# A change to a kernel

A Trainium2 kernel in Tile. Each change is traced through the code before it is run; then its result is given, and at the end why.

## The reference

~~~python
import numpy as np
import jax
import jax.numpy as jnp
def _softmax(x, axis=-1):
    return jax.nn.softmax(x, axis=axis)
def _gelu(x):
    return jax.nn.gelu(x, approximate=True)
def _silu(x):
    return jax.nn.silu(x)
def _sigmoid(x):
    return jax.nn.sigmoid(x)
def _layernorm(x, axis=-1, eps=1e-05):
    m = jnp.mean(x, axis=axis, keepdims=True)
    v = jnp.var(x, axis=axis, keepdims=True)
    return (x - m) / jnp.sqrt(v + eps)
def _scatter_add(tgt, idx, src, axis=0):
    return tgt.at[idx].add(src)
def _segment_sum(src, seg, n):
    return jax.ops.segment_sum(src, seg, n)
kernel_name = 'mk_seq_postln_d1_jaxref_r4_b56138'
def setup_inputs(seed: int=0):
    np.random.seed(seed)
    _w = jnp.asarray
    def _L0_attn_setup():
        import jax, jax.numpy as jnp
        import numpy as np
        import math
        D_MODEL = 512
        NUM_HEADS = 16
        HEAD_DIM = D_MODEL // NUM_HEADS
        key = jax.random.key(seed)
        k_x, k_wqkv, k_bqkv, k_wo, k_bo = jax.random.split(key, 5)
        B, S = (2, 512)
        scale = 1.0 / math.sqrt(D_MODEL)
        return {'x': jax.random.normal(k_x, (B, S, D_MODEL), dtype=jnp.float32), 'w_qkv': jax.random.normal(k_wqkv, (3 * D_MODEL, D_MODEL), dtype=jnp.float32) * scale, 'b_qkv': jax.random.normal(k_bqkv, (3 * D_MODEL,), dtype=jnp.float32) * 0.01, 'w_out': jax.random.normal(k_wo, (D_MODEL, D_MODEL), dtype=jnp.float32) * scale, 'b_out': jax.random.normal(k_bo, (D_MODEL,), dtype=jnp.float32) * 0.01}
    _L0_attn_in = _L0_attn_setup()
    def _L0_ffn_setup():
        import jax, jax.numpy as jnp
        import numpy as np
        ZERO_POINT = 128.0
        def _dequant(wq, scale):
            return (wq.astype(jnp.float32) - ZERO_POINT) * scale[:, None]
        key = jax.random.key(seed)
        ks = jax.random.split(key, 7)
        H, I = (512, 2048)
        B, S = (2, 512)
        hidden_state = jax.random.normal(ks[0], (B, S, H), dtype=jnp.float32)
        gate_w = jax.random.randint(ks[1], (I, H), 0, 64, dtype=jnp.int32)
        up_w = jax.random.randint(ks[2], (I, H), 0, 64, dtype=jnp.int32)
        down_w = jax.random.randint(ks[3], (H, I), 0, 64, dtype=jnp.int32)
        gate_scale = jax.random.uniform(ks[4], (I,), dtype=jnp.float32) * 0.02
        up_scale = jax.random.uniform(ks[5], (I,), dtype=jnp.float32) * 0.02
        down_scale = jax.random.uniform(ks[6], (H,), dtype=jnp.float32) * 0.02
        return {'hidden_state': hidden_state, 'gate_w': gate_w, 'gate_scale': gate_scale, 'up_w': up_w, 'up_scale': up_scale, 'down_w': down_w, 'down_scale': down_scale}
    _L0_ffn_in = _L0_ffn_setup()
    _d = {'L0_attn_x': _L0_attn_in['x'], 'L0_attn_w_qkv': _L0_attn_in['w_qkv'], 'L0_attn_b_qkv': _L0_attn_in['b_qkv'], 'L0_attn_w_out': _L0_attn_in['w_out'], 'L0_attn_b_out': _L0_attn_in['b_out'], 'L0_ffn_gate_w': _L0_ffn_in['gate_w'], 'L0_ffn_gate_scale': _L0_ffn_in['gate_scale'], 'L0_ffn_up_w': _L0_ffn_in['up_w'], 'L0_ffn_up_scale': _L0_ffn_in['up_scale'], 'L0_ffn_down_w': _L0_ffn_in['down_w'], 'L0_ffn_down_scale': _L0_ffn_in['down_scale']}
    _x0 = _d['L0_attn_x']
    _d['L0_attn_x'] = jax.random.normal(jax.random.fold_in(jax.random.key(seed), 1), (4, 512, 512), dtype=_x0.dtype)
    del _x0
    return _d
def reference(L0_attn_x, L0_attn_w_qkv, L0_attn_b_qkv, L0_attn_w_out, L0_attn_b_out, L0_ffn_gate_w, L0_ffn_gate_scale, L0_ffn_up_w, L0_ffn_up_scale, L0_ffn_down_w, L0_ffn_down_scale):
    def _L0_attn_ref(x, w_qkv, b_qkv, w_out, b_out):
        import jax, jax.numpy as jnp
        import numpy as np
        import math
        D_MODEL = 512
        NUM_HEADS = 16
        HEAD_DIM = D_MODEL // NUM_HEADS
        B, S, D = x.shape
        H, Hd = (NUM_HEADS, HEAD_DIM)
        qkv = jnp.einsum('bsd,ed->bse', x, w_qkv) + b_qkv
        qkv = qkv.reshape(B, S, 3, H, Hd)
        q = jnp.transpose(qkv[:, :, 0], (0, 2, 1, 3))
        k = jnp.transpose(qkv[:, :, 1], (0, 2, 1, 3))
        v = jnp.transpose(qkv[:, :, 2], (0, 2, 1, 3))
        scores = jnp.einsum('bhqd,bhkd->bhqk', q, k) / math.sqrt(Hd)
        causal = jnp.triu(jnp.full((S, S), -jnp.inf, dtype=scores.dtype), k=1)
        scores = scores + causal[None, None]
        attn = jax.nn.softmax(scores, axis=-1)
        out = jnp.einsum('bhqk,bhkd->bhqd', attn, v)
        out = jnp.transpose(out, (0, 2, 1, 3)).reshape(B, S, D)
        return jnp.einsum('bsd,ed->bse', out, w_out) + b_out
    def _L0_ffn_ref(hidden_state, gate_w, gate_scale, up_w, up_scale, down_w, down_scale):
        import jax, jax.numpy as jnp
        import numpy as np
        ZERO_POINT = 128.0
        def _dequant(wq, scale):
            return (wq.astype(jnp.float32) - ZERO_POINT) * scale[:, None]
        Wg = _dequant(gate_w, gate_scale)
        Wu = _dequant(up_w, up_scale)
        Wd = _dequant(down_w, down_scale)
        g = jnp.einsum('bsh,ih->bsi', hidden_state, Wg)
        u = jnp.einsum('bsh,ih->bsi', hidden_state, Wu)
        h = jax.nn.silu(g) * u
        return jnp.einsum('bsi,hi->bsh', h, Wd)
    x = L0_attn_x
    x = _layernorm(x + _L0_attn_ref(x, L0_attn_w_qkv, L0_attn_b_qkv, L0_attn_w_out, L0_attn_b_out), axis=-1)
    x = _layernorm(x + _L0_ffn_ref(x, L0_ffn_gate_w, L0_ffn_gate_scale, L0_ffn_up_w, L0_ffn_up_scale, L0_ffn_down_w, L0_ffn_down_scale), axis=-1)
    return x
_drawn_inputs = setup_inputs
def setup_inputs(seed=0):
    import zlib
    import numpy as np
    out = dict(_drawn_inputs(seed))
    spreads = {}
    factors = {}
    for name, (base, spread) in spreads.items():
        noise = np.random.default_rng([zlib.crc32(name.encode()), seed]).standard_normal(out[name].shape)
        drawn = base * np.exp(spread * noise) if base else spread * noise
        out[name] = jnp.asarray(drawn.astype(out[name].dtype))
    for name, factor in factors.items():
        out[name] = (out[name] * factor).astype(out[name].dtype)
    return out
~~~

## The kernel

This version passes the check below. Lines that stand in the diff are not repeated here, as marked.

~~~python
import math
from contextlib import ExitStack
import concourse.bass as bass
import concourse.tile as tile
from concourse import mybir
from concourse.bass import ts
from concourse.masks import make_identity
from concourse._compat import with_exitstack
F32 = mybir.dt.float32
F32R = mybir.dt.float32r
I32 = mybir.dt.int32
AF = mybir.ActivationFunctionType
ALU = mybir.AluOpType
AX = mybir.AxisListType
PSUM = bass.MemoryType.PSUM
EPS = 1e-5
# ... lines 17 to 29 stand in the diff
    b_out: bass.AP,
    gate_wT: bass.AP,
    gate_s: bass.AP,
    up_wT: bass.AP,
    up_s: bass.AP,
    down_wT: bass.AP,
    down_s: bass.AP,
    out: bass.AP,
):
    nc = tc.nc
    P = 128
    B, D, S = xT.shape
    FF = gate_wT.shape[1]
    HD = 32
    NDC = D // P
# ... lines 45 to 121 stand in the diff
            out=sel[96:100], in_=sel[96:100], compare_op=ALU.not_equal, fill=1.0, base=-r,
            pattern=[[-1, 2], [0, S]], channel_multiplier=1,
# ... lines 124 to 454 stand in the diff
    from concourse.bass_utils import run_bass_kernel_spmd
    a = {k: np.asarray(v) for k, v in inputs.items()}
# ... lines 457 to 469 stand in the diff
        "gate_s": a["L0_ffn_gate_scale"].reshape(FF // 128, 128).T,
        "up_wT": a["L0_ffn_up_w"].T,
        "up_s": a["L0_ffn_up_scale"].reshape(FF // 128, 128).T,
        "down_wT": a["L0_ffn_down_w"].T,
        "down_s": a["L0_ffn_down_scale"].reshape(1, D),
    }
    nc = bacc.Bacc("TRN2", target_bir_lowering=False, num_devices=1)
    arrays, args = {}, []
    for name, v in laid.items():
        v = np.ascontiguousarray(v)
        arrays[f"in_{name}_dram"] = v
        args.append(
            nc.dram_tensor(
                f"in_{name}_dram", v.shape, mybir.dt.from_np(v.dtype), kind="ExternalInput"
# ... lines 484 to 490 stand in the diff
~~~

## The check

Each version is built for the chip and then run in the instruction-level simulator with its race detector on. The run must end, and the outputs must be finite and agree with the reference within bounds. A version can fail by a data race, a semaphore race, a deadlock, NaN or inf, wrong values, a read of memory that it has not written, or a refusal by the build. The simulator fills memory that was never written with NaN and refuses most reads of bytes that still belong to an earlier tile. Tile gives a tile its slot at its first write; tiles of one tag take their slots in the order in which the code first writes them, while other ready work may be reordered; a deadlock over slots is found when the kernel is built.

## Change 1, to the kernel above

~~~diff
--- before.py
+++ after.py
@@ -17,13 +17,26 @@
 ZERO_POINT = 128.0
 MASKED = -3.0e38
 HI, LO = 0, 1
+NBA, NBF = 5, 3
+NKT = 3
+TLS = True
+NQ = 2
+NU = 69
+GROUP = 4
+PREFETCH = 6
+BACKLOG = 12.0
+CENG = "d"
+SLOT = "Q T0 | S0 S1 a3 V | e T1 | S2 | T2 A0 | S3 A1 | T3 M | A2"
+PHI = ("act", "act", "act", "act")
+PLO = ("pool", "pool", "pool", "pool")
 @with_exitstack
 def tile_attention_ffn_postln(
     ctx: ExitStack,
     tc: tile.TileContext,
     x: bass.AP,
     xT: bass.AP,
-    w_qkvT: bass.AP,
+    w_qkT: bass.AP,
+    w_vT: bass.AP,
     b_qk: bass.AP,
     b_v: bass.AP,
     w_outT: bass.AP,
@@ -45,77 +58,117 @@
     NFC = FF // P
     NT = S // P
     NP = D // (2 * HD)
+    NPAIR = B * NP
     QSCALE = 1.0 / math.sqrt(HD)
+    HALF = P // 2
+    DR = bass.MemoryType.DRAM
     const = ctx.enter_context(tc.tile_pool(name="const", bufs=1))
     small = ctx.enter_context(tc.tile_pool(name="small", bufs=4))
-    ps2 = ctx.enter_context(tc.tile_pool(name="ps2", bufs=2, space=PSUM))
-    ps1 = ctx.enter_context(tc.tile_pool(name="ps1", bufs=4, space=PSUM))
-    dram = ctx.enter_context(tc.tile_pool(name="dram", bufs=1, space=bass.MemoryType.DRAM))
-    def bank(name):
-        return ps1.tile([P, S], F32, tag="b1", name=name)
-    def banks2(name):
-        return ps2.tile([P, 2, S], F32, tag="b2", name=name)
+    work = ctx.enter_context(tc.tile_pool(name="work", bufs=2))
+    ps = ctx.enter_context(tc.tile_pool(name="ps", bufs=1, space=PSUM))
+    dram = ctx.enter_context(tc.tile_pool(name="dram", bufs=1, space=DR))
+    def bank(name, fill=False):
+        return ps.tile([P, S], F32, tag="f" if fill else "a", name=name, bufs=NBF if fill else NBA)
+    def u(name, dt=F32R):
+        return work.tile([P, S], dt, tag="u", name=name, bufs=NU)
     ident = const.tile([P, P], F32, name="ident")
     make_identity(nc, ident)
     ident_r = const.tile([P, P], F32R, name="ident_r")
     nc.vector.tensor_copy(ident_r, ident)
-    mask = const.tile([P, 2, P], F32, name="mask")
+    mask = const.tile([P, S], F32, name="mask")
     nc.gpsimd.memset(mask, 0.0)
     nc.gpsimd.affine_select(
-        out=mask, in_=mask, compare_op=ALU.is_ge, fill=MASKED, base=0,
-        pattern=[[0, 2], [-1, P]], channel_multiplier=1,
+        out=mask[:, S - P :], in_=mask[:, S - P :], compare_op=ALU.is_ge, fill=MASKED, base=0,
+        pattern=[[-1, P]], channel_multiplier=1,
     )
-    eps = const.tile([P, NT], F32, name="eps")
+    eps = const.tile([P, 1], F32, name="eps")
     nc.gpsimd.memset(eps, EPS)
-    neghalf = const.tile([P, NT], F32, name="neghalf")
+    neghalf = const.tile([P, 1], F32, name="neghalf")
     nc.gpsimd.memset(neghalf, -0.5)
-    def wtile(pool, name, **kw):
-        return pool.tile([P, 4, D], F32R, tag="w", name=name, **kw)
-    def u4(name):
-        return const.tile([P, 2, S], F32R, tag="u4", name=name, bufs=17)
-    def stage(name, dt=F32):
-        return const.tile([P, S], dt, tag="stage", name=name, bufs=4)
-    def split(hi, lo, src, hi_eng="pool", lo_eng="pool"):
-        if hi_eng == "pool":
-            nc.gpsimd.tensor_scalar(hi, src, 1.0, 1.0, ALU.mult, ALU.mult)
-        elif hi_eng == "dve":
-            nc.vector.tensor_copy(hi, src)
-        else:
-            nc.scalar.copy(hi, src)
-        if lo_eng == "pool":
-            nc.gpsimd.tensor_tensor(lo, src, hi.bitcast(F32), ALU.subtract)
-        else:
-            nc.vector.tensor_tensor(lo, src, hi.bitcast(F32), ALU.subtract)
-    p1 = tc.tile_pool(name="p1", bufs=2)
-    w1 = p1.__enter__()
-    q_dram = dram.tile([B, NDC, 2, P, S], F32, name="q_dram")
-    k_dram = dram.tile([B, NDC, 2, P, S], F32, name="k_dram")
+    q_dram = dram.tile([B, NDC, 3 * P, S], F32, name="q_dram")
+    k_dram = dram.tile([B, NDC, 3 * P, S], F32, name="k_dram")
+    v_dram = dram.tile([B, NT * 2, P, D], F32, name="v_dram")
+    w_dram = dram.tile([3 * NFC, P, S], F32, name="w_dram")
     x1_dram = dram.tile([B * S, D], F32, name="x1_dram")
     bqk_sb = const.tile([P, 2 * NDC], F32, name="bqk_sb")
-    bv_sb = const.tile([HD, D // HD], F32, name="bv_sb")
-    bo_sb = w1.tile([P, D], F32, name="bo_sb", bufs=1)
-    wqkv = {}
-    def load_w(t, c, src, tiles):
-        s = stage(f"ws_{t}_{c}")
+    bv_sb = const.tile([P, D], F32, name="bv_sb")
+    bo_sb = const.tile([P, D], F32, name="bo_sb")
+    ds_sb = const.tile([P, D], F32, name="ds_sb")
+    gs_sb = const.tile([P, NFC], F32, name="gs_sb")
+    us_sb = const.tile([P, NFC], F32, name="us_sb")
+    gh_sb = const.tile([P, NFC], F32, name="gh_sb")
+    gu_sb = const.tile([P, NFC], F32, name="gu_sb")
+    def to_hi(eng, hi, src):
+        if eng == "pool":
+            nc.gpsimd.tensor_scalar(hi, src, 1.0, 1.0, ALU.mult, ALU.mult)
+        elif eng == "dve":
+            nc.vector.tensor_copy(hi, src)
+        else:
+            nc.scalar.copy(hi, src)
+    def to_lo(eng, lo, src, hi):
+        e = nc.gpsimd if eng == "pool" else nc.vector
+        e.tensor_tensor(lo, src, hi.bitcast(F32), ALU.subtract)
+    def split(name, src, hi_eng, lo_eng):
+        hi, lo = u(f"{name}_hi"), u(f"{name}_lo")
+        to_hi(hi_eng, hi, src)
+        to_lo(lo_eng, lo, src, hi)
+        return hi, lo
+    PAIRS = ((HI, HI), (HI, LO), (LO, HI))
+    ws, xs, done = {}, {}, set()
+    def load_w(t, c, src, engs):
+        s = u(f"ws_{t}_{c}", F32)
         nc.sync.dma_start(s, src)
-        split(tiles[HI][:, c, :], tiles[LO][:, c, :], s, "dve", "dve" if t == 0 else "pool")
-    def weights(t):
-        tiles = [wtile(const, f"wqkv{t}_{h}", bufs=6) for h in (HI, LO)]
-        wqkv[t] = tiles
-        return tiles
-    xs = {}
-    def load_x(b, c, engs=("pool", "pool")):
-        s = stage(f"xs_{b}_{c}")
+        ws[t, c] = split(f"w_{t}_{c}", s, *engs)
+    def load_x(b, c, engs):
+        s = u(f"xs_{b}_{c}", F32)
         nc.sync.dma_start(s, xT[b, ts(c, P), :])
-        t = u4(f"xT_{b}_{c}")
-        split(t[:, HI, :], t[:, LO, :], s, *engs)
-        xs[b, c] = t
-    NKT = 3
-    k_tiles = []
+        xs[b, c] = split(f"x_{b}_{c}", s, *engs)
+    def qk_unit(b, t, hg):
+        a = bank(f"qk_{b}_{t}_{hg}", True)
+        n = 0
+        for c in range(NDC):
+            for hw, hx in PAIRS:
+                nc.tensor.matmul(
+                    a, ws[t, c][hw][:, ts(hg, P)], xs[b, c][hx],
+                    start=(n == 0), stop=(n == 3 * NDC - 1),
+                )
+                n += 1
+        hi, lo = u(f"qkh_{b}_{t}_{hg}"), u(f"qkl_{b}_{t}_{hg}")
+        bias = bqk_sb[:, t * NDC + hg : t * NDC + hg + 1]
+        nc.scalar.activation(hi, a, AF.Identity, bias=bias)
+        nc.vector.scalar_tensor_tensor(lo, a, bias, hi.bitcast(F32), ALU.add, ALU.subtract)
+        done.add(("qk", b, t, hg))
+        dst = (q_dram, k_dram)[t][b, hg].rearrange("(i p) s -> p i s", p=P)
+        twice = hi.bitcast(F32).unsqueeze(1).to_broadcast([P, 2, S])
+        if t == 0:
+            nc.sync.dma_start(dst[:, 0::2, :], twice)
+            nc.sync.dma_start(dst[:, 1, :], lo.bitcast(F32))
+        else:
+            nc.sync.dma_start(dst[:, 0:2, :], twice)
+            nc.sync.dma_start(dst[:, 2, :], lo.bitcast(F32))
+    def v_unit(b, tt):
+        a = bank(f"v_{b}_{tt}", True)
+        n = 0
+        for c in range(NDC):
+            for hx, hw in PAIRS:
+                nc.tensor.matmul(
+                    a, xs[b, c][hx][:, ts(tt, P)], ws[2, c][hw],
+                    start=(n == 0), stop=(n == 3 * NDC - 1),
+                )
+                n += 1
+        v = u(f"v_{b}_{tt}", F32)
+        nc.vector.tensor_tensor(v, a, bv_sb, ALU.add)
+        for l, part in enumerate(split(f"v_{b}_{tt}", v, "act", "pool")):
+            nc.sync.dma_start(v_dram[b, 2 * tt + l], part.bitcast(F32))
+        done.add(("v", b, tt))
+    k_tiles, v_tiles = [], []
     for i in range(NKT):
-        kt = w1.tile([P, 2, S], F32R, name=f"kstack{i}", bufs=1)
-        k_tiles.append(kt)
-    sel = w1.tile([P, 2, S], F32, tag="p", name="sel")
+        k_tiles.append(const.tile([P, 2, S], F32R, name=f"kstack{i}"))
+    for i in range(2):
+        vt = const.tile([P, 2, 2 * NT, HALF], F32R, name=f"vpair{i}")
+        nc.gpsimd.memset(vt.bitcast(F32), 0.0)
+        v_tiles.append(vt)
+    sel = work.tile([P, 2, S], F32, tag="p", name="sel")
     nc.gpsimd.memset(sel[96:100], 0.0)
     for r in (0, 2):
         nc.gpsimd.affine_select(
@@ -124,331 +177,362 @@
         )
     for kt in k_tiles:
         nc.gpsimd.tensor_scalar(kt[96:100], sel[96:100], 1.0, 1.0, ALU.mult, ALU.mult)
-    MM_US = 0.216
-    def qk_unit(b, t, hg):
-        ps = bank(f"qk_{b}_{t}_{hg}")
-        n = 0
-        for c in range(NDC):
-            for hw, hx in ((HI, HI), (HI, LO), (LO, HI)):
-                nc.tensor.matmul(
-                    ps, wqkv[t][hw][:, c, ts(hg, P)], xs[b, c][:, hx, :],
-                    start=(n == 0), stop=(n == 3 * NDC - 1),
-                )
-                n += 1
-        st = u4(f"qks_{b}_{t}_{hg}")
-        bias = bqk_sb[:, t * NDC + hg : t * NDC + hg + 1]
-        nc.scalar.activation(st[:, HI, :], ps, AF.Identity, bias=bias)
-        nc.vector.scalar_tensor_tensor(
-            st[:, LO, :], ps, bias, st[:, HI, :].bitcast(F32), ALU.add, ALU.subtract
+    spread_f = const.tile([8, 4, HD], F32, name="spread_f")
+    nc.gpsimd.memset(spread_f, 0.0)
+    for r in (0, 4):
+        nc.gpsimd.affine_select(
+            out=spread_f, in_=spread_f, compare_op=ALU.not_equal, fill=1.0, base=-r,
+            pattern=[[-1, 4], [0, HD]], channel_multiplier=1,
         )
-        dst = (q_dram, k_dram)[t][b, hg]
-        nc.sync.dma_start(dst.rearrange("l p s -> p l s"), st.bitcast(F32))
-    vs = {}
-    def v_unit(b, tt):
-        ps = bank(f"v_{b}_{tt}")
-        n = 0
-        for c in range(NDC):
-            for hx, hw in ((HI, HI), (HI, LO), (LO, HI)):
-                nc.tensor.matmul(
-                    ps, xs[b, c][:, hx, ts(tt, P)], wqkv[2][hw][:, c, :],
-                    start=(n == 0), stop=(n == 3 * NDC - 1),
-                )
-                n += 1
-        v = u4(f"v_{b}_{tt}").rearrange("p l s -> p (l s)").rearrange(
-            "p (h l d) -> p h l d", l=2, d=HD
-        )
-        ps3 = ps.rearrange("p (h d) -> p h d", d=HD)
-        nc.scalar.copy(v[:, :, HI, :], ps3)
-        nc.vector.tensor_tensor(v[:, :, LO, :], ps3, v[:, :, HI, :].bitcast(F32), ALU.subtract)
-        vs[b, tt] = v
-    qst, kst = {}, {}
+    spread = const.tile([8, 4, HD], F32R, name="spread")
+    nc.gpsimd.tensor_scalar(spread, spread_f, 1.0, 1.0, ALU.mult, ALU.mult)
+    qst, kst, vst = {}, {}, {}
     def load_qk(t):
         b, hp = divmod(t, NP)
-        hg, r0 = hp // 2, (hp % 2) * 2 * HD
-        q = w1.tile([P, 2, S], F32R, tag="qstack", name=f"qst_{t}", bufs=2)
+        need({("qk", b, i, hp // 2) for i in (0, 1)})
+        hg, r0 = hp // 2, (hp % 2) * 2
+        q = work.tile([P, 2, S], F32R, tag="qstack", name=f"qst_{t}", bufs=NQ)
         k = k_tiles[t % NKT]
-        for dst, src, parts in ((q, q_dram, (HI, LO, HI)), (k, k_dram, (HI, HI, LO))):
-            for i, h in enumerate(parts):
-                nc.sync.dma_start(
-                    dst[i * HD : (i + 1) * HD].bitcast(F32),
-                    src[b, hg, h, r0 : r0 + 2 * HD, :].rearrange("(j d) s -> d j s", j=2),
-                )
+        for dst, src in ((q, q_dram), (k, k_dram)):
+            nc.sync.dma_start(
+                dst[0:96].bitcast(F32),
+                src[b, hg].rearrange("(r h) s -> r h s", h=4)[:, r0 : r0 + 2, :],
+            )
         qst[t], kst[t] = q, k
-    nmax, tot = {}, {}
+    def load_v(t):
+        b, hp = divmod(t, NP)
+        need({("v", b, tt) for tt in range(NT)})
+        v = v_tiles[t % 2]
+        for j in range(2):
+            h = 2 * hp + j
+            nc.sync.dma_start(
+                v[:, j].bitcast(F32)[:, :, j * HD : (j + 1) * HD],
+                v_dram[b, :, :, h * HD : (h + 1) * HD].rearrange("c p d -> p c d"),
+            )
+        vst[t] = v
+    mx, tot, rt = {}, {}, {}
     def s_unit(t, qt):
         n = (qt + 1) * P
         if qt == 0:
-            nmax[t] = small.tile([P, NT, 2], F32, tag="nmax", name=f"nmax_{t}")
+            mx[t] = small.tile([P, NT, 2], F32, tag="mx", name=f"mx_{t}")
             tot[t] = small.tile([P, NT, 2], F32, tag="tot", name=f"tot_{t}")
         if qt < 2:
-            sc = bank(f"sc_{t}_{qt}")[:, : 2 * n].rearrange("p (j n) -> p j n", j=2)
-        else:
-            sc = banks2(f"sc_{t}_{qt}")[:, :, :n]
+            a = bank(f"sc_{t}_{qt}")
+            sc = [a[:, j * n : (j + 1) * n] for j in range(2)]
+        else:
+            sc = [bank(f"sc_{t}_{qt}_{j}")[:, :n] for j in range(2)]
         for j in range(2):
             nc.tensor.matmul(
-                sc[:, j, :], qst[t][0:96, j, ts(qt, P)], kst[t][0:96, j, :n],
-                start=True, stop=True,
-            )
-        nc.vector.tensor_tensor(sc[:, :, ts(qt, P)], sc[:, :, ts(qt, P)], mask, ALU.add)
-        nm = nmax[t][:, qt, :]
-        nc.vector.tensor_reduce(nm, sc, AX.X, ALU.max, negate=True)
+                sc[j], qst[t][0:96, j, ts(qt, P)], kst[t][0:96, j, :n], start=True, stop=True
+            )
+        for j in range(2):
+            nc.vector.tensor_tensor_reduce(
+                sc[j], sc[j], mask[:, S - n :], 1.0, MASKED, ALU.add, ALU.max,
+                mx[t][:, qt, j : j + 1],
+            )
         nms = small.tile([P, 2], F32, tag="nms", name=f"nms_{t}_{qt}")
-        nc.vector.tensor_scalar(nms, nm, QSCALE, None, ALU.mult)
+        nc.vector.tensor_scalar(nms, mx[t][:, qt, :], -QSCALE, None, ALU.mult)
         for j in range(2):
             nc.scalar.activation(
-                sc[:, j, :], sc[:, j, :], AF.Exp, bias=nms[:, j : j + 1], scale=QSCALE,
+                sc[j], sc[j], AF.Exp, bias=nms[:, j : j + 1], scale=QSCALE,
                 accum_out=tot[t][:, qt, j : j + 1],
             )
-    def lse_unit(t):
-        ln = small.tile([P, NT, 2], F32, tag="ln", name=f"ln_{t}")
-        nc.scalar.activation(ln, tot[t], AF.Ln)
-        a = small.tile([P, NT, 2], F32, tag="lse", name=f"lse_{t}")
-        nc.vector.scalar_tensor_tensor(a, ln, -1.0 / QSCALE, nmax[t], ALU.mult, ALU.add)
-        ahl = small.tile([P, NT, 2, 2], F32R, tag="lsehl", name=f"lsehl_{t}")
-        nc.vector.tensor_copy(ahl[:, :, HI, :], a)
-        nc.vector.tensor_tensor(ahl[:, :, LO, :], a, ahl[:, :, HI, :].bitcast(F32), ALU.subtract)
-        ps = bank(f"lset_{t}")
+    def rows(name, hl, k):
+        a = bank(name)
         for qt in range(NT):
-            nc.tensor.transpose(
-                ps[0:4, ts(qt, P)].bitcast(F32R),
-                ahl[:, qt, :, :].rearrange("p l j -> p (l j)"), ident_r,
-            )
-        for j in range(2):
-            nc.scalar.copy(qst[t][96:100, j, :], ps[0:4, :])
-    pT = {}
+            nc.tensor.transpose(a[0:k, ts(qt, P)].bitcast(F32R), hl[:, qt], ident_r)
+        return a
+    def max_unit(t):
+        hl = small.tile([P, NT, 2, 2], F32R, tag="mhl", name=f"mhl_{t}")
+        nc.vector.tensor_scalar(hl[:, :, HI, :], mx[t], -1.0, None, ALU.mult)
+        nc.vector.scalar_tensor_tensor(
+            hl[:, :, LO, :], mx[t], -1.0, hl[:, :, HI, :].bitcast(F32), ALU.mult, ALU.subtract
+        )
+        a = rows(f"mrow_{t}", hl.rearrange("p t l j -> p t (l j)"), 4)
+        for j in range(2):
+            nc.scalar.copy(qst[t][96:100, j, :], a[0:4, :])
+    pT, avs = {}, {}
     def st_unit(t, kc):
         n = S - kc * P
         if kc >= 2:
-            st = bank(f"st_{t}_{kc}")[:, : 2 * n].rearrange("p (j n) -> p j n", j=2)
-        else:
-            st = banks2(f"st_{t}_{kc}")[:, :, :n]
+            a = bank(f"st_{t}_{kc}")
+            st = [a[:, j * n : (j + 1) * n] for j in range(2)]
+        else:
+            st = [bank(f"st_{t}_{kc}_{j}")[:, :n] for j in range(2)]
+        p = work.tile([P, 2, S], F32, tag="p", name=f"p_{t}_{kc}")[:, :, :n]
         for j in range(2):
             nc.tensor.matmul(
-                st[:, j, :], kst[t][0:100, j, ts(kc, P)], qst[t][0:100, j, kc * P :],
+                st[j], kst[t][0:100, j, ts(kc, P)], qst[t][0:100, j, kc * P :],
                 start=True, stop=True,
             )
-        p = w1.tile([P, 2, S], F32, tag="p", name=f"p_{t}_{kc}")[:, :, :n]
-        nc.scalar.activation(p, st, AF.Exp, scale=QSCALE)
+        if kc >= 2:
+            nc.scalar.activation(
+                p, a[:, : 2 * n].rearrange("p (j n) -> p j n", j=2), AF.Exp, scale=QSCALE
+            )
+        else:
+            for j in range(2):
+                nc.scalar.activation(p[:, j, :], st[j], AF.Exp, scale=QSCALE)
         nc.gpsimd.affine_select(
             out=p[:, :, :P], in_=p[:, :, :P], compare_op=ALU.is_ge, fill=0.0, base=0,
             pattern=[[0, 2], [1, P]], channel_multiplier=-1,
         )
-        hl = w1.tile([P, 2, 2, n], F32R, tag=f"pT{kc}", name=f"pT_{t}_{kc}", bufs=1)
-        split(hl[:, HI], hl[:, LO], p, "dve", "pool")
+        hl = work.tile([P, 2, 2, n], F32R, tag=f"pT{kc}", name=f"pT_{t}_{kc}", bufs=1)
+        to_hi(PHI[kc], hl[:, HI], p)
+        to_lo(PLO[kc], hl[:, LO], p, hl[:, HI])
         pT[t, kc] = hl
-    oT = {}
-    oT_f = {}
-    def av_unit(t, j):
-        b, hp = divmod(t, NP)
-        h = 2 * hp + j
-        hg = h // 4
-        av = bank(f"av_{t}_{j}")
-        n = 0
-        for kc in range(NT):
+    def av_unit(t, kc):
+        if kc == 0:
+            avs[t] = bank(f"av_{t}")
+        hl = pT.pop((t, kc))
+        for j in range(2):
             for l in (HI, LO):
                 nc.tensor.matmul(
-                    av[0:64, kc * P :],
-                    vs[b, kc][:, h, :, :].rearrange("p l d -> p (l d)"),
-                    pT[t, kc][:, l, j, :],
-                    start=(n == 0), stop=(n == 2 * NT - 1),
+                    avs[t][:, kc * P :], vst[t][:, j, 2 * kc : 2 * kc + 2, :].rearrange("p l d -> p (l d)"), hl[:, l, j, :],
+                    start=(kc == j == l == 0), stop=(kc == NT - 1 and j == l == 1),
                 )
-                n += 1
-        low = w1.tile([HD, S], F32, tag="vlow", name=f"vlow_{t}_{j}")
-        nc.scalar.copy(low, av[HD : 2 * HD, :])
-        if h % 4 == 0:
-            oT_f[b, hg] = w1.tile([P, S], F32, tag="oTf", name=f"oTf_{b}_{hg}")
+    oT, oT_f = {}, {}
+    def end_unit(t):
+        b, hp = divmod(t, NP)
+        hg, odd = hp // 2, hp % 2
+        a = avs.pop(t)
+        low = u(f"vlow_{t}", F32)
+        nc.scalar.copy(low[0:HALF], a[HALF:P, :])
+        if not odd:
+            oT_f[b, hg] = u(f"oTf_{b}_{hg}", F32)
+            rt[b, hg] = small.tile([P, NT, 4], F32, tag="rt", name=f"rt_{b}_{hg}")
         o = oT_f[b, hg]
-        r = (h % 4) * HD
-        nc.vector.scalar_tensor_tensor(
-            o[r : r + HD, :], av[0:HD, :], bv_sb[:, h : h + 1], low, ALU.add, ALU.add
+        nc.vector.tensor_tensor(
+            o[odd * HALF : (odd + 1) * HALF], a[0:HALF, :], low[0:HALF], ALU.add
         )
-        if h % 4 == 3:
-            t4 = u4(f"oT_{b}_{hg}")
-            split(t4[:, HI, :], t4[:, LO, :], o)
-            oT[b, hg] = t4
+        r = rt[b, hg]
+        nc.vector.reciprocal(r[:, :, 2 * odd : 2 * odd + 2], tot[t])
+        if odd:
+            hl = small.tile([P, NT, 2, 4], F32R, tag="rhl", name=f"rhl_{b}_{hg}")
+            nc.vector.tensor_copy(hl[:, :, HI, :], r)
+            nc.vector.tensor_tensor(
+                hl[:, :, LO, :], r, hl[:, :, HI, :].bitcast(F32), ALU.subtract
+            )
+            a = rows(f"rrow_{t}", hl.rearrange("p t l j -> p t (l j)"), 8)
+            r8 = u(f"r8_{t}")
+            nc.scalar.copy(r8[0:8], a[0:8, :])
+            nc.tensor.matmul(
+                a, spread.rearrange("r h d -> r (h d)"), r8[0:8], start=True, stop=True
+            )
+            nc.vector.tensor_tensor(o, a, o, ALU.mult)
+            oT[b, hg] = split(f"oT_{b}_{hg}", o, "pool", "pool")
     def layernorm(tag, dst, src):
         st = small.tile([P, 6], F32, tag="st", name=f"st_{tag}")
         nc.vector.bn_stats(st, src)
         mv = small.tile([P, 2], F32, tag="mv", name=f"mv_{tag}")
         nc.vector.bn_aggr(mv, st)
         var = small.tile([P, 1], F32, tag="var", name=f"var_{tag}")
-        nc.gpsimd.tensor_tensor(var, mv[:, 1:2], eps[:, 0:1], ALU.add)
+        nc.gpsimd.tensor_tensor(var, mv[:, 1:2], eps, ALU.add)
         rstd = small.tile([P, 1], F32, tag="rstd", name=f"rstd_{tag}")
-        nc.gpsimd.tensor_tensor(rstd, var, neghalf[:, 0:1], ALU.pow)
+        nc.gpsimd.tensor_tensor(rstd, var, neghalf, ALU.pow)
         nc.vector.tensor_scalar(dst, src, mv[:, 0:1], rstd, ALU.subtract, ALU.mult)
+    X1 = {}
     def out_unit(b, tt):
-        xt = w1.tile([P, D], F32, tag="xres", name=f"xres_{b}_{tt}")
-        nc.sync.dma_start(xt, x[ts(b * NT + tt, P), :])
-        nc.gpsimd.tensor_tensor(xt, xt, bo_sb, ALU.add)
-        ps = bank(f"op_{b}_{tt}")
+        t = u(f"xres_{b}_{tt}", F32)
+        nc.sync.dma_start(t, x[ts(b * NT + tt, P), :])
+        nc.gpsimd.tensor_tensor(t, t, bo_sb, ALU.add)
+        a = bank(f"op_{b}_{tt}", True)
         n = 0
         for c in range(NDC):
-            for ho, hw in ((HI, HI), (HI, LO), (LO, HI)):
+            for ho, hw in PAIRS:
                 nc.tensor.matmul(
-                    ps, oT[b, c][:, ho, ts(tt, P)], wo[hw][:, c, :],
+                    a, oT[b, c][ho][:, ts(tt, P)], ws[3, c][hw],
                     start=(n == 0), stop=(n == 3 * NDC - 1),
                 )
                 n += 1
-        nc.vector.tensor_tensor(xt, ps, xt, ALU.add)
-        layernorm(f"a{b}_{tt}", xt, xt)
-        nc.sync.dma_start(x1_dram[ts(b * NT + tt, P), :], xt)
-    tiles = weights(0)
+        nc.vector.tensor_tensor(t, a, t, ALU.add)
+        layernorm(f"a{b}_{tt}", t, t)
+        nc.sync.dma_start(x1_dram[ts(b * NT + tt, P), :], t)
+        X1[b, tt] = t
+    def w_source(i):
+        kind, fc = divmod(i, NFC)
+        if kind == 2:
+            return down_wT[ts(fc, P), :]
+        return (gate_wT, up_wT)[kind][:, ts(fc, P)].rearrange("(c p) n -> p c n", p=P)
+    def load_wf(b, i):
+        w = u(f"w_{b}_{i}")
+        if b > 0:
+            nc.sync.dma_start(w.bitcast(F32), w_dram[i])
+            return w
+        s = u(f"wi_{i}", I32)
+        nc.sync.dma_start(s if i >= 2 * NFC else s.rearrange("p (c n) -> p c n", n=P), w_source(i))
+        if CENG[i % len(CENG)] == "d":
+            nc.vector.tensor_scalar(w, s, -ZERO_POINT, None, ALU.add)
+        else:
+            nc.gpsimd.tensor_scalar(w, s, -ZERO_POINT, 1.0, ALU.add, ALU.mult)
+        nc.sync.dma_start(w_dram[i], w.bitcast(F32))
+        return w
+    NG = NFC // GROUP
+    w_order = []
+    for g in range(NG):
+        for fc in range(g * GROUP, (g + 1) * GROUP):
+            w_order += [fc, NFC + fc]
+        w_order += [2 * NFC + fc for fc in range(g * GROUP, (g + 1) * GROUP)]
+    w_stream = [(b, i) for b in range(B) for i in w_order]
+    wf = {}
+    w_pos = [0]
+    def prefetch(b, i):
+        upto = b * len(w_order) + w_order.index(i) + PREFETCH
+        while w_pos[0] < min(upto + 1, len(w_stream)):
+            bb, ii = w_stream[w_pos[0]]
+            wf[bb, ii] = load_wf(bb, ii)
+            w_pos[0] += 1
+    x1T = {}
+    def x1T_unit(b, c):
+        a = bank(f"tx_{b}_{c}", True)
+        for tt in range(NT):
+            nc.tensor.transpose(a[:, ts(tt, P)], X1[b, tt][:, ts(c, P)], ident)
+        hi, lo = u(f"x1h_{b}_{c}"), u(f"x1l_{b}_{c}")
+        nc.scalar.copy(hi, a)
+        to_lo("dve", lo, a, hi)
+        x1T[b, c] = hi, lo
+    gate_ps, hs = {}, {}
+    def gate_unit(b, fc, up):
+        i = fc + (NFC if up else 0)
+        prefetch(b, i)
+        a = bank(f"gu_{b}_{i}", True)
+        w = wf.pop((b, i))
+        n = 0
+        for c in range(NDC):
+            for l in (HI, LO):
+                nc.tensor.matmul(
+                    a, w[:, ts(c, P)], x1T[b, c][l], start=(n == 0), stop=(n == 2 * NDC - 1)
+                )
+                n += 1
+        if not up:
+            th = u(f"th_{b}_{fc}", F32)
+            nc.scalar.activation(th, a, AF.Tanh, scale=gh_sb[:, fc : fc + 1])
+            nc.vector.scalar_tensor_tensor(th, th, 1.0, a, ALU.add, ALU.mult)
+            gate_ps[b, fc] = th
+        else:
+            h = u(f"h_{b}_{fc}", F32)
+            nc.vector.scalar_tensor_tensor(
+                h, a, gu_sb[:, fc : fc + 1], gate_ps.pop((b, fc)), ALU.mult, ALU.mult
+            )
+            hs[b, fc] = split(f"h_{b}_{fc}", h, "act", "pool")
+    ys = {}
+    def down_unit(b, g, tt):
+        fcs = range(g * GROUP, (g + 1) * GROUP)
+        for fc in fcs:
+            prefetch(b, 2 * NFC + fc)
+        a = bank(f"dn_{b}_{g}_{tt}", True)
+        n = 0
+        for fc in fcs:
+            for l in (HI, LO):
+                nc.tensor.matmul(
+                    a, hs[b, fc][l][:, ts(tt, P)], wf[b, 2 * NFC + fc],
+                    start=(n == 0), stop=(n == 2 * GROUP - 1),
+                )
+                n += 1
+        if g == 0:
+            y = u(f"y_{b}_{tt}", F32)
+            nc.scalar.copy(y, a)
+            ys[b, tt] = y
+            return
+        y = ys[b, tt]
+        nc.vector.tensor_tensor(y, a, y, ALU.add)
+        if g == NG - 1:
+            nc.gpsimd.tensor_tensor(y, y, ds_sb, ALU.mult)
+            nc.gpsimd.tensor_tensor(y, y, X1[b, tt], ALU.add)
+            layernorm(f"f{b}_{tt}", y, y)
+            nc.sync.dma_start(out[ts(b * NT + tt, P), :], y)
+    def ffn_units(b):
+        units = [(0.5, lambda c=c: x1T_unit(b, c)) for c in range(NDC)]
+        for g in range(NG):
+            for fc in range(g * GROUP, (g + 1) * GROUP):
+                units += [(1.73, lambda fc=fc, up=up: gate_unit(b, fc, up)) for up in (0, 1)]
+            units += [(0.43 * GROUP, lambda g=g, tt=tt: down_unit(b, g, tt)) for tt in range(NT)]
+        return units
     for c in range(NDC):
-        load_w(0, c, w_qkvT[ts(c, P), 0:D], tiles)
-        load_x(0, c, ("dve", "dve"))
+        load_w(0, c, w_qkT[ts(c, P), 0:D], ("act", "dve"))
+        load_x(0, c, ("dve", "pool"))
     nc.sync.dma_start(bqk_sb, b_qk)
-    for t in (1, 2):
-        tiles = weights(t)
+    for c in range(NDC):
+        load_w(1, c, w_qkT[ts(c, P), D : 2 * D], ("act", "dve"))
+    for c in range(NDC):
+        load_w(2, c, w_vT[ts(c, P), :], ("act", "dve"))
+    nc.sync.dma_start(bv_sb, b_v.partition_broadcast(P))
+    def late_loads():
+        nc.sync.dma_start(bo_sb, b_out.partition_broadcast(P))
+        nc.sync.dma_start(ds_sb, down_s.partition_broadcast(P))
+        nc.sync.dma_start(gs_sb, gate_s)
+        nc.sync.dma_start(us_sb, up_s)
+        nc.vector.tensor_scalar(gh_sb, gs_sb, 0.5, None, ALU.mult)
+        nc.vector.tensor_tensor(gu_sb, gh_sb, us_sb, ALU.mult)
         for c in range(NDC):
-            load_w(t, c, w_qkvT[ts(c, P), t * D : (t + 1) * D], tiles)
-    nc.sync.dma_start(bv_sb, b_v)
-    nc.sync.dma_start(bo_sb, b_out.partition_broadcast(P))
-    wo = [w1.tile([P, 4, D], F32R, name=f"wo{h}", bufs=1) for h in (HI, LO)]
-    def load_wo():
-        for c in range(NDC):
-            load_w(3, c, w_outT[ts(c, P), :], wo)
-    def qkv_units(b):
-        u = []
-        if b > 0:
-            u.append((0, lambda: [load_x(b, c) for c in range(NDC)]))
-        for hg in range(NDC):
-            for t in range(2):
-                u.append((2.6, lambda t=t, hg=hg: qk_unit(b, t, hg)))
-            u.append((2.6, lambda tt=hg: v_unit(b, tt)))
-        return u
+            load_w(3, c, w_outT[ts(c, P), :], ("act", "pool"))
+    def qk_units(b, hgs):
+        return [(2.6, lambda t=t, hg=hg: qk_unit(b, t, hg)) for hg in hgs for t in range(2)]
+    def v_units(b):
+        return [(2.6, lambda tt=tt: v_unit(b, tt)) for tt in range(NT)]
     fill = []
     def filler(us):
         while fill and us > 0:
             w, f = fill.pop(0)
             f()
             us -= w
-    for _, f in qkv_units(0):
+    def need(units):
+        while units - done:
+            fill.pop(0)[1]()
+    for _, f in qk_units(0, [0]) + v_units(0):
         f()
-    load_wo()
-    NPAIR = B * NP
+    fill += qk_units(0, [1, 2, 3])
+    for b in range(1, B):
+        fill.append((0, lambda b=b: [load_x(b, c, ("act", "pool")) for c in range(NDC)]))
+        fill += qk_units(b, [0]) + v_units(b) + qk_units(b, [1, 2, 3])
+    late_loads()
     load_qk(0)
+    load_v(0)
     load_qk(1)
-    for t in range(NPAIR + 2):
+    for qt in range(NT):
+        s_unit(0, qt)
+    max_unit(0)
+    NSUB = len(SLOT.split("|"))
+    def end(t):
+        end_unit(t)
         b, hp = divmod(t, NP)
-        if hp == 0 and b + 1 < B:
-            fill += qkv_units(b + 1)
-        if hp == 2 and b > 0:
-            for tt in range(NT):
-                fill.insert(2 * tt, (2.6, lambda b=b, tt=tt: out_unit(b - 1, tt)))
-        share = sum(w for w, _ in fill) / max(1, (NP - hp) if b < B else 1)
-        s = t < NPAIR
-        st = 0 <= t - 1 < NPAIR
-        av = 0 <= t - 2
-        if av:
-            av_unit(t - 2, 0)
-        if s:
-            s_unit(t, 0)
-            s_unit(t, 1)
-        filler(share / 4)
-        if av:
-            av_unit(t - 2, 1)
-        if st:
-            lse_unit(t - 1)
-        if s:
-            s_unit(t, 2)
-        filler(share / 4)
-        if st:
-            st_unit(t - 1, 0)
-            st_unit(t - 1, 1)
-        if s:
-            s_unit(t, 3)
-        filler(share / 4)
-        if st:
-            st_unit(t - 1, 2)
-            st_unit(t - 1, 3)
-        if t + 2 < NPAIR:
-            load_qk(t + 2)
-        filler(share / 4)
-    for tt in range(NT):
-        out_unit(B - 1, tt)
-    p1.__exit__(None, None, None)
-    w2 = ctx.enter_context(tc.tile_pool(name="p2", bufs=2))
-    gs_sb = w2.tile([P, NFC], F32, name="gs_sb", bufs=1)
-    nc.sync.dma_start(gs_sb, gate_s)
-    us_sb = w2.tile([P, NFC], F32, name="us_sb", bufs=1)
-    nc.sync.dma_start(us_sb, up_s)
-    ds_sb = w2.tile([P, D], F32, name="ds_sb", bufs=1)
-    nc.sync.dma_start(ds_sb, down_s.partition_broadcast(P))
-    wf = {}
-    for i, (name, g) in enumerate(
-        [("g", 0), ("u", 0), ("g", 1), ("u", 1), ("g", 2), ("u", 2), ("g", 3), ("u", 3)]
-        + [("d", g) for g in range(4)]
-    ):
-        w = wtile(const, f"w{name}{g}", bufs=6) if i < 6 else wtile(w2, f"w{name}{g}", bufs=6)
-        for c in range(4):
-            s = stage(f"wi_{name}{g}{c}", I32)
-            if name == "d":
-                src = down_wT[ts(4 * g + c, P), :]
-            else:
-                src = {"g": gate_wT, "u": up_wT}[name][ts(c, P), ts(g, D)]
-            nc.sync.dma_start(s, src)
-            nc.vector.tensor_scalar(w[:, c, :], s, -ZERO_POINT, None, ALU.add)
-        wf[name, g] = w
-    X1, x1T = {}, {}
-    def transpose_x1(b):
-        for tt in range(NT):
-            X1[b, tt] = w2.tile([P, D], F32, tag="x1", name=f"x1_{b}_{tt}", bufs=4)
-            nc.sync.dma_start(X1[b, tt], x1_dram[ts(b * NT + tt, P), :])
-        for c in range(NDC):
-            tp = bank(f"tx_{b}_{c}")
-            for tt in range(NT):
-                nc.tensor.transpose(tp[:, ts(tt, P)], X1[b, tt][:, ts(c, P)], ident)
-            t = w2.tile([P, 2, S], F32R, tag="x1T", name=f"x1T_{b}_{c}", bufs=4)
-            nc.scalar.copy(t[:, HI, :], tp)
-            nc.vector.tensor_tensor(t[:, LO, :], tp, t[:, HI, :].bitcast(F32), ALU.subtract)
-            x1T[b, c] = t
-    def gate_up(b):
-        hs = []
-        for fc in range(NFC):
-            ps = banks2(f"gu_{b}_{fc}")
-            for i, name in enumerate(("g", "u")):
-                n = 0
-                for c in range(NDC):
-                    for h in (HI, LO):
-                        nc.tensor.matmul(
-                            ps[:, i, :], wf[name, fc // 4][:, c, ts(fc % 4, P)], x1T[b, c][:, h, :],
-                            start=(n == 0), stop=(n == 2 * NDC - 1),
-                        )
-                        n += 1
-            g = stage(f"g_{b}_{fc}")
-            nc.scalar.activation(g, ps[:, 0, :], AF.Silu, scale=gs_sb[:, fc : fc + 1])
-            hf = stage(f"hf_{b}_{fc}")
-            nc.vector.scalar_tensor_tensor(
-                hf, ps[:, 1, :], us_sb[:, fc : fc + 1], g, ALU.mult, ALU.mult
-            )
-            h = u4(f"h_{b}_{fc}")
-            split(h[:, HI, :], h[:, LO, :], hf, "act", "dve")
-            hs.append(h)
-        return hs
-    def down(b, hs):
-        for tt in range(NT):
-            ps = bank(f"dn_{b}_{tt}")
-            n = 0
-            for fc in range(NFC):
-                for h in (HI, LO):
-                    nc.tensor.matmul(
-                        ps, hs[fc][:, h, ts(tt, P)], wf["d", fc // 4][:, fc % 4, :],
-                        start=(n == 0), stop=(n == 2 * NFC - 1),
-                    )
-                    n += 1
-            t = w2.tile([P, D], F32, tag="y", name=f"y_{b}_{tt}")
-            nc.vector.tensor_tensor(t, ps, ds_sb, ALU.mult)
-            x1 = stage(f"x1r_{b}_{tt}")
-            nc.sync.dma_start(x1, x1_dram[ts(b * NT + tt, P), :])
-            nc.vector.tensor_tensor(t, t, x1, ALU.add)
-            layernorm(f"f{b}_{tt}", t, t)
-            nc.sync.dma_start(out[ts(b * NT + tt, P), :], t)
-    transpose_x1(0)
-    for b in range(B):
-        hs = gate_up(b)
-        if b + 1 < B:
-            transpose_x1(b + 1)
-        down(b, hs)
+        if hp == NP - 1:
+            fill[0:0] = [(2.6, lambda tt=tt: out_unit(b, tt)) for tt in range(NT)]
+            fill.extend(ffn_units(b))
+    for t in range(NPAIR):
+        b, hp = divmod(t, NP)
+        nxt = t + 1 < NPAIR
+        for i, ops in enumerate(SLOT.split("|")):
+            for op in ops.split():
+                k = op[0]
+                n = int(op[1]) if len(op) > 1 else 0
+                if k == "S" and nxt:
+                    s_unit(t + 1, n)
+                elif k == "M" and nxt:
+                    max_unit(t + 1)
+                elif k == "T":
+                    st_unit(t, n)
+                elif k == "A":
+                    av_unit(t, n)
+                elif k == "E":
+                    end(t)
+                elif k == "a" and t > 0:
+                    av_unit(t - 1, n)
+                elif k == "e" and t > 0:
+                    end(t - 1)
+                elif k == "Q" and t + 2 < NPAIR:
+                    load_qk(t + 2)
+                elif k == "V" and nxt:
+                    load_v(t + 1)
+            left = 0 if b == 0 else BACKLOG
+            steps = (NP - hp) * NSUB - i
+            filler(max(0, sum(w for w, _ in fill) - left) / steps)
+    for op in SLOT.replace("|", " ").split():
+        if op[0] == "a":
+            av_unit(NPAIR - 1, int(op[1]))
+        elif op[0] == "e":
+            end(NPAIR - 1)
+    for _, f in fill:
+        f()
 def kernel(**inputs):
     import numpy as np
     import concourse.bacc as bacc
@@ -457,13 +541,17 @@
     x = a["L0_attn_x"]
     B, S, D = x.shape
     FF = a["L0_ffn_gate_w"].shape[0]
-    b_qkv = a["L0_attn_b_qkv"]
+    w_qkv, b_qkv = a["L0_attn_w_qkv"], a["L0_attn_b_qkv"]
+    def by_dim(v):
+        v = v[: 2 * D].reshape(2 * D // 128, 4, 32, -1)
+        return v.transpose(0, 2, 1, 3).reshape(2 * D, -1)
     laid = {
         "x": x.reshape(B * S, D),
         "xT": x.transpose(0, 2, 1),
-        "w_qkvT": a["L0_attn_w_qkv"].T,
-        "b_qk": b_qkv[: 2 * D].reshape(2 * D // 128, 128).T,
-        "b_v": b_qkv[2 * D :].reshape(D // 32, 32).T,
+        "w_qkT": by_dim(w_qkv).T,
+        "w_vT": w_qkv[2 * D :].T,
+        "b_qk": by_dim(b_qkv).reshape(2 * D // 128, 128).T,
+        "b_v": b_qkv[2 * D :].reshape(1, D),
         "w_outT": a["L0_attn_w_out"].T,
         "b_out": a["L0_attn_b_out"].reshape(1, D),
         "gate_wT": a["L0_ffn_gate_w"].T,
@@ -484,7 +572,7 @@
             ).ap()
         )
     args.append(nc.dram_tensor("out_0_dram", (B * S, D), F32, kind="ExternalOutput").ap())
-    with tile.TileContext(nc) as tc:
+    with tile.TileContext(nc, schedule_with_timeline_sim=TLS) as tc:
         tile_attention_ffn_postln(tc, *args)
     r = run_bass_kernel_spmd(nc, [arrays], core_ids=[0])
     return r.results[0]["out_0_dram"].reshape(B, S, D)
~~~

### Trace

1. The diff, hunk by hunk.
 - Constants: banks 5+3, `NU = 69`, the `SLOT` program.
 - Pools: one PSUM pool with tags "a" and "f", one SBUF tag "u"; mask widened; q/k DRAM tiles re-laid, v/w DRAM tiles added.
 - `qk_unit`, `v_unit` and the loaders: three stacked copies of q/k in DRAM, v sent through DRAM, v pairs zero-padded.
 - Softmax: max rows replace log-sum-exp rows; 1/tot is applied afterwards through `spread`.
 - FFN: streamed weights, tanh in place of Silu, down in groups of four, run as filler.
 - Host: `by_dim` permutation, split weights, `schedule_with_timeline_sim=TLS`.

2. Does SBUF fit?
 - const: ident pair 1024, mask 2048, bqk 32, bv/bo/ds 6144, four scale tiles 256, kstack 12288, vpair 2×(2·8·64·4)=8192, spread pair 1024, eps and neghalf 8. That is 31016.
 - work: u 69×2048=141312, p 8192, qstack 8192, pT 8192+6144+4096+2048=20480. That is 178176.
 - small: 32+32+8+64+64+128+24+8+4+4=368, times 4 = 1472.
 - The total is 210664. The Trainium skill's SBUF page gives about 208 KiB usable, 212992. With each small tile rounded up to 32 bytes it grows by about 500, still below. PSUM: 5+3 banks of 2 KiB, exactly 8.

3. Does the q/k layout agree across host, DRAM and load? `by_dim` makes row = group·128 + d·4 + h. Bias and weight use the same permutation. In `q_dram[b, hg]`, row i·128+d·4+h viewed as `"(r h) s"` with h=4 gives r=i·32+d. The load of `r0 : r0 + 2` yields [96,2,512]. For q, `0::2` gets hi and 1 gets lo; for k, 0:2 gets hi and 2 gets lo. Products: hi·hi + lo·hi + hi·lo. Correct for hp=0 (r0=0) and hp=7 (hg=3, r0=2).

4. Max and exponent. `mask[:, S - n :]` has its triangle in the last 128 columns: at qt=0 n=128, at qt=3 n=512. `tensor_tensor_reduce` reads one PSUM and one SBUF input, which is legal. Its signature is not printed; in the order written it is add, then max into `mx`. `tot` sums exp(QSCALE·(s−mx)). `max_unit` writes −mx as hi and lo into rows 96..99, and kstack holds ones at p=j and p=2+j, so `st_unit` yields s−mx. The exponent stays moderate above the diagonal, and `affine_select` zeroes that part.

5. Value product. `load_v` fills only columns j·32..j·32+31 of each 64 block; the rest come from `memset(vt.bitcast(F32), 0.0)`, so no bytes are unwritten. The output partition is l·64+j·32+d. The first matmul (kc=j=l=0) has start and covers all 512 columns; later ones add to sub-ranges. `end_unit` adds rows 64..127 to 0..63, then writes half `odd`. Row = (h%4)·32+d matches chunk c of `w_outT`.

6. Could the F32 memset be refused for F32R matmul operands? Elsewhere `spread` and kstack rows pass through a rounding `tensor_scalar`; here zeros are stored through a bitcast. Zero is exact in either form, so the numbers are safe. Whether the builder demands an F32R-typed producer the Trainium skill does not say. This stays a residual risk.

7. Normalisation. `tot[t]` is read in `end(t)`, run in slot t+1 after S0 for t+2: three live, four buffers. `rhl` rows are l·4+h; `spread` has ones at p=h and p=4+h, so the product gives hi+lo reciprocals on all 128 rows. The bank is reused after `r8` is copied out, and the copy orders that reuse. `bv` is added inside v, and weights summing to one keep it right.

8. Does buffer reuse in the slots hold?
 - vpair: a3 of t−1 precedes `V`, which loads t+1 into the same tile (same parity).
 - pT3: a3(t−1) in sub 1 precedes T3(t) in sub 6. pT0: A0(t) precedes T0(t+1).
 - kstack (t+2)%3 = (t−1)%3, last read by T3(t−1).

9. `NQ = 2`: `load_qk(t + 2)` at the head of slot t needs the slot of qst[t], which T0..T3(t) still read. Is this a cycle? T(t) needs rows from `max_unit(t)` in slot t−1, kst[t] and qst[t] already loaded, and pT slots freed by a units of t−1, whose vst came from slot t−2. Nothing in T(t) needs qst[t+2]. S units in slot t use t+1, loaded once T3(t−1) ended. Other loads use other tags and may be scheduled past the waiting one. Apart from this wait for the slot of qst[t], every dependency named here goes backwards; no cycle.

10. Tag "a": av(t) holds one bank from A0 to `e` of t+1; each S or T unit takes at most two, rows one. Within five. Tag "f" tiles are all transient.

11. Tag "u", 69 slots. In b=0: qkv weights 24, wo 8, x 8, the next x's 12 with staging, transients about 6, oT 8: at most about 66 if all overlap, and fewer in code order because `load_x(b+1)` follows the last qk unit of b. With `left = 0` and steps=1 at t=7, all qkv filler drains in b=0, freeing 32. Later: wo 8, oT 8, X1 4 (8 around the seam, when BACKLOG leaves about seven units), y 4, x1T 8, hs 8, weights about 10, transients 5: about 59. No slot cycle.

12. FFN. `gh`=0.5·gs and `gu`=gh·us; (tanh+1)·raw·up·gu equals silu(g)·u. Prefetch always reaches at least index+6; for b>0 `w_dram[i]` was written by the b=0 pass, all 48 entries coming earlier in `w_stream`. down starts y at g=0 and adds for g=1..3; the last multiplies ds and adds X1, a tile still live. gpsimd operands are all SBUF (`v`, `h`, `o`, `p`, `y` among them), so PSUM is never touched by it.

13. `need` and `filler`: load_qk(8) at t=6 and load_v(8) at t=7 pop the batch-1 units they require. At the end a3 and `e` run for pair 31, then the rest of fill. Nothing is dropped.

14. Weighing: arithmetic, layouts, slots and space close. The riskiest new access is the matmul over the padded vpair, closed by its memset and by a3 preceding `V`. Open points are builder matters: the bitcast memset, the unprinted `tensor_tensor_reduce` form and the timeline scheduling option. The forecast is a pass, with a build refusal as the likeliest alternative and a slot deadlock next.

Verdict before the run: it passes the check (chance of passing: 77 in 100).

### Result

The version passed the check.

## Why change 1 passed

A near version produced NaN or inf:

~~~text
NonfiniteError: k_dram_86 has 98304 nan elements, 100%
~~~

From that version to this one (the hunks that bear on the fault; 7 others are left out):

~~~diff
--- before.py
+++ after.py
@@ -19,12 +19,13 @@
 HI, LO = 0, 1
 NBA, NBF = 5, 3
-NKT = 2
+NKT = 3
 TLS = True
-NU = 71
+NQ = 2
+NU = 69
 GROUP = 4
 PREFETCH = 6
 BACKLOG = 12.0
-CONV = 2
-SLOT = "Q T0 | V S0 S1 a3 | e T1 | S2 | T2 A0 | S3 A1 | T3 M | A2"
+CENG = "d"
+SLOT = "Q T0 | S0 S1 a3 V | e T1 | S2 | T2 A0 | S3 A1 | T3 M | A2"
 PHI = ("act", "act", "act", "act")
 PLO = ("pool", "pool", "pool", "pool")
@@ -114,5 +115,5 @@
         return hi, lo
     PAIRS = ((HI, HI), (HI, LO), (LO, HI))
-    ws, xs = {}, {}
+    ws, xs, done = {}, {}, set()
     def load_w(t, c, src, engs):
         s = u(f"ws_{t}_{c}", F32)
@@ -137,4 +138,5 @@
         nc.scalar.activation(hi, a, AF.Identity, bias=bias)
         nc.vector.scalar_tensor_tensor(lo, a, bias, hi.bitcast(F32), ALU.add, ALU.subtract)
+        done.add(("qk", b, t, hg))
         dst = (q_dram, k_dram)[t][b, hg].rearrange("(i p) s -> p i s", p=P)
         twice = hi.bitcast(F32).unsqueeze(1).to_broadcast([P, 2, S])
@@ -187,6 +190,7 @@
     def load_qk(t):
         b, hp = divmod(t, NP)
+        need({("qk", b, i, hp // 2) for i in (0, 1)})
         hg, r0 = hp // 2, (hp % 2) * 2
-        q = work.tile([P, 2, S], F32R, tag="qstack", name=f"qst_{t}", bufs=NKT)
+        q = work.tile([P, 2, S], F32R, tag="qstack", name=f"qst_{t}", bufs=NQ)
         k = k_tiles[t % NKT]
         for dst, src in ((q, q_dram), (k, k_dram)):
@@ -470,4 +476,7 @@
             f()
             us -= w
+    def need(units):
+        while units - done:
+            fill.pop(0)[1]()
     for _, f in qk_units(0, [0]) + v_units(0):
         f()
~~~

The tightest place is the first trip: at t=0, `Q` calls `load_qk(2)` before any `filler`. Pair 2 needs group hp // 2 = 1, whose units still wait in `fill`. In the passing version `need({("qk", b, i, hp // 2) for i in (0, 1)})` pops both first, so the DRAM writes stand before the loads in code order.

The near version has neither `need` nor `done`. Its `load_qk(2)` reads `q_dram` and `k_dram` of group 1 before any writer is traced. The message fits: 98304 = 96·2·512, exactly one such load, all NaN.

That `k_dram` is named rather than `q_dram` likely follows from slots. The q load waits for the slot of `qst_0`, which T3(0) still reads, while the k load waits only on S units already traced. With `NKT = 2` it also overwrites `k_tiles[0]` ahead of T0(0). That second fault is masked by the NaN (not run alone). `NKT = 3` removes it, since (t+2)%3 is the tile of t−1.

The rule comes from code and message: Tile orders a read only after writes already traced, and the simulator fills unwritten memory with NaN.

On a chip. No chip run of this version is shown, and a pass in the simulator leaves that open.

The trace in hindsight. The forecast was right. Step 13 decides it, with step 8 closing the k tile.

Step 13 is false in "load_qk(8) at t=6 and load_v(8) at t=7 pop the batch-1 units". The popping call is `load_qk(2)` at t=0, two units. The other 40 weighted units then go one per filler call, 40 calls, so `fill` is empty after t=4 and both named calls pop nothing.

Step 12 is false in "Prefetch always reaches at least index+6": `min(upto + 1, len(w_stream))` caps it for the last six entries, harmlessly.

The space sum of step 2, 210664, recounts correctly. The pass settles the doubts about the bitcast memset, the `tensor_tensor_reduce` form and the timeline option, for build and simulator only.

To carry over. When producers sit in a paced work queue and consumers are issued by a schedule, walk the very first consumer call and check that its producer was traced earlier. Check as well that a tile loaded ahead is not one the current trip still reads.
